# A change to a kernel

A Trainium2 kernel in Tile. Each change is traced through the code before it is run; then its result is given, and at the end why.

## The inputs

The reference program's inputs, by name, type and shape:

~~~text
x: float32 [8, 128, 36, 36]
L0_conv_c0: float32 [1, 128, 1, 1]
L0_conv_w_x: float32 [128, 128, 1, 1]
L0_conv_b_x: float32 [128]
L0_conv_w_qx: float32 [128, 128, 3, 3]
L0_conv_w_qc: float32 [128, 128, 3, 3]
L0_conv_w_kx: float32 [128, 128, 3, 3]
L0_conv_w_kc: float32 [128, 128, 3, 3]
L0_conv_w_vx: float32 [128, 128, 3, 3]
L0_conv_w_vc: float32 [128, 128, 3, 3]
L0_conv_w_z: float32 [128, 256, 1, 1]
L0_conv_b_z: float32 [128]
L0_conv_w_n: float32 [128, 256, 1, 1]
L0_conv_b_n: float32 [128]
L0_conv_w_h: float32 [128, 384, 1, 1]
L0_conv_b_h: float32 [128]
L0_conv_w_o: float32 [128, 128, 1, 1]
L0_conv_b_o: float32 [128]
L1_attn_mask: bool [4, 512]
L1_attn_Wq: float32 [128, 128]
L1_attn_bq: float32 [128]
L1_attn_Wk: float32 [128, 128]
L1_attn_bk: float32 [128]
L1_attn_w: float32 [128]
L1_attn_bw: float32 [1]
L1_ffn_gate_w: float32 [64, 128]
L1_ffn_gate_b: float32 [64]
L1_ffn_weight1: float32 [64, 129, 512]
L1_ffn_weight2: float32 [64, 513, 128]
~~~

## The kernel

This version passes the check below. Parts that the changes do not touch are left out, as marked.

~~~python
from collections import deque
from contextlib import ExitStack
import concourse.bass as bass
import concourse.tile as tile
from concourse import mybir
from concourse.masks import make_identity
from concourse._compat import with_exitstack
F32 = mybir.dt.float32
AF = mybir.ActivationFunctionType
ALU = mybir.AluOpType
AX = mybir.AxisListType
NB, C, H, W = 8, 128, 36, 36
N = H * W
HV, WV = H - 2, W - 2
HW = W // 2
D = HV * WV
CH = 432
NCH = N // CH
RC = H // NCH
T = 108
NT = N // T
TPC = CH // T
KT = [(j, min(128, N - j)) for j in range(0, N, 128)]
NKT = len(KT)
REM = KT[-1][1]
DT = 116
DTILES = [(o, min(DT, D - o)) for o in range(0, D, DT)]
NDT = len(DTILES)
KROWS = [(0, 12), (12, 11), (23, 11)]
G = 32
E, HID, O = 64, 512, 128
NHC = HID // 128
EG = 4
NGR = E // EG
NF = 8
FIVES = 4 * 5 * (NF // 2)
SLOTS = []
for m in range(NF // 2):
    for i in range(2):
        half = (m + i) % 2
        SLOTS.append((m, [slice(64 * half + 32 * h, 64 * half + 32 * h + 32) for h in range(2)]))
    SLOTS.append((NF // 2 + m, [slice(64 * h, 64 * h + 64) for h in range(2)]))
NP = len(SLOTS)
IN_TURN = [m + i for m in range(NF // 2) for i in (0, NF // 2)]
LAG = 3
SHIFT = 6.5
DVE_PAIRS = (1, 4, 7, 10)
MORE_PAIRS = (3, 9)
TURNS = (2, 5, 8, 11)
NEXT_AT = {k: IN_TURN[i : i + 2] for k, i in zip(TURNS, (1, 3, 5, 7))}
PACE = 400
HALVES = [slice(0, 64), slice(64, 128)]
REM_BANKS = [[(q + i, rows) for i in range(2) for rows in HALVES] for q in (0, 2)]
REM_BANKS.append([(NF // 2 + i, slice(0, 128)) for i in range(4)])
REM_SLOTS = [REM_BANKS[:2], REM_BANKS[2:]]
@with_exitstack
# ... lines 57 to 84 left out
):
    nc = tc.nc
    mm = nc.tensor.matmul
    ctx.enter_context(tc.manual_schedule())
    const = ctx.enter_context(tc.tile_pool(name="const", bufs=1))
    small = ctx.enter_context(tc.tile_pool(name="small", bufs=3))
    dram = ctx.enter_context(
        tc.tile_pool(name="dram", bufs=1, space=bass.MemoryType.DRAM)
    )
    def loaded(ap, name, pool=const, tag=None):
        t = pool.tile(list(ap.shape), F32, tag=tag or name, name=name)
        nc.sync.dma_start(t, ap)
        return t
    kd = [dram.tile([NKT, 128, NF * 128], F32, tag=f"kd{b % 2}", name=f"kd{b}") for b in range(NB)]
    tokd = [dram.tile([N, C], F32, tag=f"tokd{b % 2}", name=f"tokd{b}") for b in range(NB)]
    t2d = [dram.tile([C, N], F32, tag=f"t2d{b}", name=f"t2d{b}") for b in range(NB)]
    gd = [dram.tile([E, N], F32, tag=f"gd{b}", name=f"gd{b}") for b in range(NB)]
    pooled_s = const.tile([128, E * NB + 32 - NB], F32, tag="pooled", name="pooled")
    nc.gpsimd.memset(pooled_s[:, E * NB :], 0.0)
    pooled = pooled_s[:, : E * NB].rearrange("p (e b) -> p e b", b=NB)
    ident = const.tile([128, 128], F32, tag="ident", name="ident")
    make_identity(nc, ident)
    with ExitStack() as loop, ExitStack() as score:
        def pool(name, bufs, stack=loop, side="left", space=bass.MemoryType.SB):
            return stack.enter_context(
                tc.tile_pool(name=name, bufs=bufs, side=side, space=space)
            )
        big = pool("big", 8, ctx)
        etp = pool("etp", NKT + 1, ctx)
        one = pool("one", 1, ctx)
        chunks = pool("chunks", 8)
        two = pool("two", 2)
        kfp = pool("kfp", 3, score, "right")
        kstp = pool("kstp", 3, score, "right")
        qfp = pool("qfp", NF + 1, score, "right")
        lp = pool("lp", 2, score, "right")
        rpp = pool("rpp", 3, score, "right")
        acc = pool("acc", 2, score, "right")
        ps_d = pool("ps_d", 2, score, "right", bass.MemoryType.PSUM)
        ps_n = pool("ps_n", 4, space=bass.MemoryType.PSUM)
        def big_tile(name):
            return big.tile([128, NT * 128], F32, tag="big", name=name)
        def chunk_tile(name):
            return chunks.tile([128, CH], F32, tag="chunk", name=name)
        def aux(name):
            return ps_n.tile([128, 512], F32, tag="n", name=name)
        xs = {}
        def load_x(b):
            xs[b] = big_tile(f"x{b}")
            nc.sync.dma_start(xs[b][:, :N], x[b])
        raw_taps, turned_taps = {}, {}
        def load_raw_taps(w, name):
            h = big_tile(name)[:, : 12 * C].rearrange("p (y j c) -> p y j c", y=3, j=4)
            g = w.rearrange("i (y x) o -> i y x o", x=3)
            g1 = chunk_tile("g1")[:, : 3 * C].rearrange("p (y c) -> p y c", y=3)
            nc.sync.dma_start(h[:, :, 0, :], g[:, :, 0, :])
            nc.sync.dma_start(h[:, :, 3, :], g[:, :, 2, :])
            nc.sync.dma_start(g1, g[:, :, 1, :])
            raw_taps[name] = (h, g1)
# ... lines 144 to 146 left out
        load_raw_taps(w_k, "wk_t")
        w_in = [loaded(w, "w_in", chunks, "chunk") for w in (wq1, wk1)]
        load_raw_taps(w_v, "wv_t")
        load_raw_taps(w_q, "wq_t")
# ... lines 151 to 158 left out
        bw_s = const.tile([128, 1], F32, tag="bw", name="bw_s")
        nc.sync.dma_start(bw_s, bw.to_broadcast([128, 1]))
        gw_s = loaded(gate_w, "gate_w")
        gb_s = loaded(gate_b, "gate_b")
        eps = const.tile([128, 1], F32, tag="eps", name="eps")
        nc.gpsimd.memset(eps, 1e-5)
        ones = const.tile([128, 128], F32, tag="ones", name="ones")
        nc.gpsimd.memset(ones, 1.0)
        gavg = const.tile([C, C], F32, tag="gavg", name="gavg")
        gavg3 = gavg.rearrange("p (g r) -> p g r", r=C // G)
# ... lines 169 to 177 left out
        pairs = const.tile([128, 2, 2], F32, tag="pairs", name="pairs")
# ... lines 179 to 183 left out
        by_key = const.tile([128, 2, REM], F32, tag="by_key", name="by_key")
        for s in range(2):
            nc.vector.tensor_reduce(
                by_key[:, s, :], ident.rearrange("p (b m) -> p m b", m=REM), AX.X, ALU.add
            )
        xpad = one.tile([C, H + 2, W + 2], F32, tag="xpad", name="xpad")
        nc.gpsimd.memset(xpad, 0.0)
        xwin = one.tile([C, 4, (H + 2) * HW], F32, tag="xwin", name="xwin")
        for r in (0, H + 1):
            nc.gpsimd.memset(xwin[:, :, r * HW : (r + 1) * HW], 0.0)
        hb = const.tile([C, 1], F32, tag="hb", name="hb")
        def context():
# ... lines 196 to 202 left out
            vc = small.tile([C, 1], F32, tag="vc", name="vc")
# ... lines 204 to 209 left out
        LNEXP = "natural_log_exp_and_others"
        nc.scalar.preload_act_table_set(LNEXP)
        def rsqrt(dst, var):
            nc.scalar.activation(dst, var, AF.Ln, bias=eps[: var.shape[0]])
            nc.scalar.activation(dst, dst, AF.Exp, scale=-0.5)
        TAKE = (False, 0)
        def step(rest=1):
            return (False, rest)
        def matmuls(rest=0):
            return (True, rest)
        behind = [0]
        def bmm(out, lhsT, rhs, **kw):
            behind[0] += max(out.free_size(), 128) + 20
            mm(out, lhsT, rhs, **kw)
        def turned_to(out, in_, identity):
            behind[0] += 148
            nc.tensor.transpose(out, in_, identity)
# ... lines 227 to 249 left out
        def turn_taps(name, eng):
            h, g1 = raw_taps[name]
            half = chunk_tile("half")[:, : 3 * C].rearrange("p (y c) -> p y c", y=3)
            eng.tensor_add(half, h[:, :, 0, :], h[:, :, 3, :])
            eng.tensor_scalar(half, half, 0.5, None, ALU.mult)
            eng.tensor_scalar(g1, g1, 0.5, None, ALU.mult)
            eng.tensor_add(h[:, :, 1, :], half, g1)
            eng.tensor_sub(h[:, :, 2, :], half, g1)
            turned_taps[name] = dram.tile([C, 12 * C], F32, tag=name, name=f"{name}_d")
            nc.sync.dma_start(turned_taps[name], h.rearrange("p y j c -> p (y j c)"))
        def load_taps(name):
            if name in raw_taps:
                return raw_taps.pop(name)[0]
            t = big_tile(name)[:, : 12 * C]
            nc.sync.dma_start(t, turned_taps[name])
            return t.rearrange("p (y j c) -> p y j c", y=3, j=4)
        taps = {}
        def normal(b):
# ... lines 268 to 273 left out
            st = small.tile([C, NCH, 6], F32, tag="gn_st", name="gn_st")
# ... lines 275 to 277 left out
            mv = small.tile([C, 2], F32, tag="gn_mv", name="gn_mv")
# ... lines 279 to 283 left out
            gm = small.tile([C, 1], F32, tag="gm", name="gm")
            nc.vector.tensor_copy(gm, pm[:, :1])
            dev = small.tile([C, 1], F32, tag="dev", name="dev")
# ... lines 287 to 294 left out
            rs = small.tile([C, 1], F32, tag="gn_rs", name="gn_rs")
# ... lines 296 to 305 left out
            bxn = small.tile([C, 1], F32, tag="bxn", name="bxn")
# ... lines 307 to 327 left out
        def grid(t, width):
            return t.rearrange("p (a b) -> p a b", b=width)
        def conv_keys(b):
            k = convolved["k"] = big_tile("k0")
            if b == 0:
                taps["k"] = load_taps("wk_t")
            for r0, nr in KROWS:
                yield from conv_turns(
                    taps["k"], (r0, nr), 1, grid(k[:, r0 * WV : (r0 + nr) * WV], WV), True
                )
        def tanh_parts(h):
            def exp():
                nc.scalar.activation(h, h, AF.Exp, scale=2.0)
            def log():
                nc.scalar.activation(h, h, AF.Ln, bias=ones[:, 0:1])
            def share():
                nc.scalar.activation(h, h, AF.Exp, scale=-1.0)
                nc.gpsimd.tensor_scalar(h, h, -2.0, 1.0, ALU.mult, ALU.add)
            return exp, log, share
# ... lines 347 to 390 left out
                def total(j):
                    n = DTILES[j][1]
                    of = ex[0] if j == 1 else tot
                    nc.gpsimd.tensor_add(tot[:n], of[:n], ex[j][:n])
# ... lines 395 to 458 left out
        def signs():
            sign = big_tile("sign")[:, : NF * 128]
            nc.gpsimd.memset(sign, 0.0)
            for n, first, half in ((5, 0, sign[:, : NF * 64]), (6, FIVES, sign[:, NF * 64 :])):
                groups = NF * 64 >> n
                for r in range(n):
                    v = half.rearrange("p (g h b l) -> p g h b l", g=groups, b=2, l=2**r)
                    for bit, value in ((0, -1.0), (1, 1.0)):
                        w = v[:, :, :, bit, :]
# ... lines 468 to 472 left out
            return sign
        feat = {}
        def features(sign):
            for name, wt_s in zip(("a_q", "a_k"), w_in):
                tp = aux("w_t")
                nc.tensor.transpose(tp[:, :C], wt_s, ident)
                yield
                wT = chunk_tile("wT")[:, :C]
                nc.vector.tensor_copy(wT, tp[:, :C])
                yield
                a = const.tile([C, NF * 128], F32, tag=name, name=name)
                for o in range(0, NF * 128, 512):
                    pa = aux("pa")
                    mm(pa, wT, sign[:, o : o + 512], start=True, stop=True)
                    yield
                    nc.vector.tensor_copy(a[:, o : o + 512], pa)
                feat[name] = a
            wb = small.tile([128, 2], F32, tag="wb", name="wb")
            nc.vector.tensor_copy(wb[:, 0:1], w1_s)
            nc.vector.tensor_add(wb[:, 1:2], bq_s, bk_s)
            yield
            pcs = aux("pcs")
            for q in range(NF):
                mm(pcs[:, 2 * q : 2 * q + 2], sign[:, q * 128 : (q + 1) * 128], wb,
                   start=True, stop=True)
            yield
            cs_s = const.tile([128, NF], F32, tag="cs", name="cs_s")
            fb_s = const.tile([128, NF], F32, tag="fb", name="fb_s")
            pcs2 = pcs[:, : 2 * NF].rearrange("p (q t) -> p q t", t=2)
            nc.vector.tensor_copy(cs_s, pcs2[:, :, 0])
            nc.vector.tensor_scalar(fb_s, pcs2[:, :, 1], -SHIFT, None, ALU.add)
            absw = small.tile([128, 1], F32, tag="absw", name="absw")
            nc.vector.tensor_scalar(absw, w1_s, -1.0, None, ALU.mult)
            nc.vector.tensor_tensor(absw, absw, w1_s, ALU.max)
            yield
            psw = aux("psw")
            mm(psw[:, :1], ones, absw, start=True, stop=True)
            yield
            eb_s = const.tile([128, 1], F32, tag="eb", name="eb_s")
            nc.vector.tensor_sub(eb_s, bw_s, psw[:, :1])
            feat.update(cs_s=cs_s, fb_s=fb_s, eb_s=eb_s)
        prepared, made = {}, set()
        def tokens(b):
            r = xs.pop(b)
            tok = big_tile("tok")[:, : NKT * C].rearrange("p (t c) -> p t c", c=C)
            st = small.tile([128, NKT, 6], F32, tag="ln_st", name="ln_st")
            mv = small.tile([128, NKT, 2], F32, tag="ln_mv", name="ln_mv")
            nc.gpsimd.memset(mv, 1.0)
            yield matmuls(2)
            for g in range(0, NKT, 4):
                tp = aux("tpl")
                some = list(range(g, min(g + 4, NKT)))
                for t in some:
                    o, n = KT[t]
                    turned_to(
                        tp[:n, (t - g) * C : (t - g + 1) * C], r[:, o : o + n], ident
                    )
                yield TAKE
                full = sum(KT[t][1] == 128 for t in some)
                nc.vector.tensor_copy(
                    tok[:, g : g + full, :],
                    tp[:, : full * C].rearrange("p (t c) -> p t c", c=C),
                )
                for t in some[full:]:
                    n = KT[t][1]
                    nc.vector.tensor_copy(tok[:n, t, :], tp[:n, (t - g) * C : (t - g + 1) * C])
                yield matmuls()
            full = N // 128
# ... lines 541 to 545 left out
            for t, (o, n) in enumerate(KT):
                nc.vector.bn_stats(st[:n, t, :], tok[:n, t, :])
                nc.vector.bn_aggr(mv[:n, t, :], st[:n, t, :])
                if t % 2 == 1:
                    yield step()
            yield step(1)
            rs = small.tile([128, NKT], F32, tag="ln_rs", name="ln_rs")
            rsqrt(rs, mv[:, :, 1])
            xh = big_tile("xh")[:, : NKT * (C + 1)].rearrange("p (t c) -> p t c", c=C + 1)
            nc.gpsimd.memset(xh[:, :, C : C + 1], 1.0)
            yield matmuls(1)
            for g in range(0, NKT, 2):
                tp = aux("tpn")
                some = list(range(g, min(g + 2, NKT)))
                for t in some:
                    o, n = KT[t]
                    turned_to(tp[:n, (t - g) * C : (t - g + 1) * C], r[:, o : o + n], ident)
                yield TAKE
                behind[0] += 250 * len(some)
                for t in some:
                    n = KT[t][1]
                    nc.vector.tensor_scalar(
                        xh[:n, t, :C], tp[:n, (t - g) * C : (t - g + 1) * C],
                        mv[:n, t, 0:1], rs[:n, t : t + 1], ALU.subtract, ALU.mult,
                    )
                yield matmuls()
            xT = big_tile("xT")[:, :N]
            yield matmuls(2)
            for g in range(0, NKT, 4):
                tp = aux("tpc")
                some = list(range(g, min(g + 4, NKT)))
                for t in some:
                    o, n = KT[t]
                    turned_to(
                        tp[:, (t - g) * 128 : (t - g) * 128 + n], xh[:n, t, :C], ident[:n, :n]
                    )
                yield TAKE
                lo, hi = KT[g][0], KT[some[-1]][0] + KT[some[-1]][1]
                nc.vector.tensor_copy(xT[:, lo:hi], tp[:, : hi - lo])
                yield matmuls()
            xr = two.tile([128, C + 1], F32, tag="xr", name="xr")
            for i in range(TPC):
                nc.sync.dma_start(xr[32 * i : 32 * i + REM], xh[:REM, NKT - 1, :])
            prepared[b] = (xh, xT, xr)
        def first_tokens(c, hp):
            r = xs[0][:, :N]
            if c == 0:
                xh = big_tile("xh")[:, : NKT * (C + 1)].rearrange("p (t c) -> p t c", c=C + 1)
                nc.gpsimd.memset(xh[:, :, C : C + 1], 1.0)
                xr = two.tile([128, C + 1], F32, tag="xr", name="xr")
                prepared[0] = (xh, big_tile("xT")[:, :N], xr)
            xh, xT, xr = prepared[0]
            cols = slice(c * CH, (c + 1) * CH)
            for part in tanh_parts(hp[:, cols]):
                yield step(1)
                part()
            yield matmuls(2)
            po = aux("po0")
            bmm(po[:, :CH], wo_s, hp[:, cols], start=True, stop=True)
            yield TAKE
            nc.vector.scalar_tensor_tensor(
                r[:, cols], po[:, :CH], bo_s, r[:, cols], ALU.add, ALU.add
            )
            yield matmuls(1)
            for some in ([(0, 1, 2)], [(3, 4, 5)], [(6, 7, 8), (9, 10)])[c]:
                tp = aux("tpl")
                for i, t in enumerate(some):
                    o, n = KT[t]
                    turned_to(tp[:n, i * C : (i + 1) * C], r[:, o : o + n], ident)
                yield TAKE
                tok = chunk_tile("tok")[:, : 3 * C].rearrange("p (t c) -> p t c", c=C)
                st = small.tile([128, 3, 6], F32, tag="ln_st", name="ln_st")
                mv = small.tile([128, 3, 2], F32, tag="ln_mv", name="ln_mv")
                full = sum(KT[t][1] == 128 for t in some)
                if full < len(some):
                    nc.vector.memset(mv, 1.0)
                nc.vector.tensor_copy(
                    tok[:, :full, :], tp[:, : full * C].rearrange("p (t c) -> p t c", c=C)
# ... lines 624 to 633 left out
                for i, t in enumerate(some):
                    n = KT[t][1]
                    nc.vector.bn_stats(st[:n, i, :], tok[:n, i, :])
                    nc.vector.bn_aggr(mv[:n, i, :], st[:n, i, :])
                yield step(1)
                rs = small.tile([128, 3], F32, tag="ln_rs", name="ln_rs")[:, : len(some)]
                rsqrt(rs, mv[:, : len(some), 1])
                yield step(1)
                for i, t in enumerate(some):
                    n = KT[t][1]
                    nc.vector.tensor_scalar(
                        xh[:n, t, :C], tok[:n, i, :], mv[:n, i, 0:1], rs[:n, i : i + 1],
                        ALU.subtract, ALU.mult,
                    )
                yield matmuls(1)
# ... lines 649 to 660 left out
        def keys(b, tiles):
            xT = prepared[b][1]
            yield matmuls(1)
            for t in tiles:
                o, n = KT[t]
                first = (b, t) == (0, order[0])
                if first:
                    kf_of[0] = kfp.tile([128, NF, 128], F32, tag="kf", name="kf")
                for q0 in (0, NF // 2):
# ... lines 670 to 677 left out
                    else:
                        ks = kstp.tile([128, NF // 2, 128], F32, tag="ks", name="ks")
# ... lines 680 to 693 left out
        def query_block(b, c, q, qf):
            xT = prepared[b][1]
            pq = aux("pq1")
            bmm(pq[:, :CH], feat["a_q"][:, q * 128 : (q + 1) * 128], xT[:, c * CH : (c + 1) * CH],
               start=True, stop=True)
            yield TAKE
            nc.scalar.activation(qf[:, 0, :], pq[:, :CH], AF.Exp, bias=feat["fb_s"][:, q : q + 1])
            nc.gpsimd.tensor_scalar(
                qf[:, 1, :], qf[:, 0, :], feat["cs_s"][:, q : q + 1], None, ALU.mult
            )
            yield matmuls()
        attended = {}
        early = {}
        def attend_early(b, c, es):
            xh, _, xr = prepared[b]
            held = [chunk_tile("sums") for _ in range(TPC // 2)]
            for i in range(TPC):
                at = (i % 2) * (C + 1)
                sums = early[i] = held[i // 2][:T, at : at + C + 1]
                for some in (order[:5], order[6 : NKT - 2] + order[5:6]):
# ... lines 714 to 716 left out
                    if some[0] == order[0]:
                        nc.vector.tensor_copy(sums, pa)
                    else:
                        nc.vector.tensor_add(sums, pa, sums)
                    yield matmuls()
        def weigh(pa, i, some, es, xh, xr):
            for j in some:
                if j < NKT - 1:
                    e, v = es[j][:, i * T : (i + 1) * T], xh[:, j, :]
                else:
                    rows = slice(32 * i, 32 * i + REM)
                    e, v = es[j][rows, :T], xr[rows]
                bmm(pa, e, v, start=(j == some[0]), stop=(j == some[-1]))
        def attend(b, c, es):
            xh, _, xr = prepared[b]
            if c == 0:
                t2 = big_tile("t2").rearrange("p (t c) -> p t c", c=128)
                mv = two.tile([T, NT, 2], F32, tag="t2_mv", name="t2_mv")
                attended[b] = (t2, mv)
            t2, mv = attended[b]
            own = range(c * TPC, (c + 1) * TPC)
            for at in own:
                nc.sync.dma_start(t2[:T, at, :], tokd[b][at * T : (at + 1) * T])
            for i, at in enumerate(own):
                if i in early:
                    parts, sums = (order[NKT - 2 :],), early[i]
                else:
                    parts = (range(6), range(6, NKT))
                    sums = two.tile([T, C + 1], F32, tag="sums", name="sums")
# ... lines 746 to 753 left out
                inv = small.tile([T, 1], F32, tag="inv", name="inv")
                nc.vector.reciprocal(inv, pa[:, C : C + 1])
                nc.vector.scalar_tensor_tensor(
                    t2[:T, at, :], pa[:, :C], inv, t2[:T, at, :], ALU.mult, ALU.add
                )
                st = small.tile([T, 6], F32, tag="t2_st", name="t2_st")
                nc.vector.bn_stats(st, t2[:T, at, :])
                nc.vector.bn_aggr(mv[:, at, :], st)
                yield matmuls()
            if c == NCH - 1:
                prepared.pop(b)
            if b == NB - 1:
                yield from gate_logits(b, [c])
        def gating(b):
            yield from gate_logits(b, range(NCH))
            yield from gate_tokens(b)
        logits = {}
        def gate_logits(b, chunks):
            t2, mv = attended[b]
            if b not in logits:
                logits[b] = (
                    big_tile("probs")[:E, :N],
                    small.tile([E, NCH], F32, tag="mx", name="mx"),
                )
            pr, mx = logits[b]
            tiles = range(chunks[0] * TPC, (chunks[-1] + 1) * TPC)
            yield step(2)
            rs = small.tile([T, len(tiles)], F32, tag="t2_rs", name="t2_rs")
            rsqrt(rs, mv[:, tiles[0] : tiles[-1] + 1, 1])
            yield matmuls()
            def turned(c, name):
                tp = aux("tp2")
                for j in range(TPC):
                    turned_to(tp[:, j * T : (j + 1) * T], t2[:T, c * TPC + j, :], ident[:T, :T])
                return tp, chunk_tile(name)
            for c in chunks:
                tp, tt = turned(c, "t2T")
                yield TAKE
                nc.vector.tensor_copy(tt, tp[:, :CH])
                nc.sync.dma_start(t2d[b][:, c * CH : (c + 1) * CH], tt)
                yield matmuls(1)
                for j0 in range(0, TPC, 2):
                    tp = aux("tp3")
                    for j in (j0, j0 + 1):
                        turned_to(tp[:T, j * C : (j + 1) * C], tt[:, j * T : (j + 1) * T], ident)
                    yield TAKE
                    behind[0] += 500
                    for j in (j0, j0 + 1):
                        t = c * TPC + j
                        nc.vector.tensor_scalar(
                            t2[:T, t, :], tp[:T, j * C : (j + 1) * C],
                            mv[:, t, 0:1], rs[:, t - tiles[0] : t - tiles[0] + 1],
                            ALU.subtract, ALU.mult,
                        )
                    yield matmuls()
            for c in chunks:
                tp, xc = turned(c, "xc")
                yield TAKE
                nc.vector.tensor_copy(xc, tp[:, :CH])
                yield matmuls(2)
                pg = aux("pg")
                bmm(pg[:E, :CH], gw_s, xc, start=True, stop=True)
                yield TAKE
                nc.vector.tensor_scalar(
                    pr[:, c * CH : (c + 1) * CH], pg[:E, :CH], gb_s, None, ALU.add, ALU.max,
                    accum_out=mx[:, c : c + 1],
                )
                yield matmuls()
        def gate_tokens(b):
            t2, _ = attended.pop(b)
            pr, mx = logits.pop(b)
            nm = small.tile([E, 1], F32, tag="nm", name="nm")
            yield step()
            nc.vector.tensor_reduce(nm, mx, AX.X, ALU.max, negate=True)
            yield step(2)
            top = small.tile([E, 8], F32, tag="top", name="top")
            inv = small.tile([E, 1], F32, tag="ginv", name="ginv")
            tot = small.tile([E, NCH], F32, tag="tot", name="tot")
            gt = big_tile("gt")[:E, :N]
            if b == NB - 1:
                nc.scalar.activation(pr, pr, AF.Exp, bias=nm, accum_out=tot[:, 0:1])
                nc.vector.reciprocal(inv, tot[:, 0:1])
                nc.scalar.activation(pr, pr, AF.Copy, scale=inv)
                nc.vector.max(out=top, in_=pr)
                nc.vector.match_replace(out=gt, in_to_replace=top, in_values=pr, imm_value=0.0)
                nc.vector.tensor_sub(gt, pr, gt)
            else:
                parts = [slice(c * CH, (c + 1) * CH) for c in range(NCH)]
                tops = gt[:, : NCH * 8].rearrange("p (c k) -> p c k", k=8)
                for c, cols in enumerate(parts):
                    nc.scalar.activation(
                        pr[:, cols], pr[:, cols], AF.Exp, bias=nm, accum_out=tot[:, c : c + 1]
                    )
                    yield step()
                yield step()
                nc.vector.tensor_reduce(inv, tot, AX.X, ALU.add)
                nc.vector.reciprocal(inv, inv)
                for cols in parts:
                    yield step()
                    nc.gpsimd.tensor_scalar(pr[:, cols], pr[:, cols], inv, None, ALU.mult)
                for c, cols in enumerate(parts):
                    yield step()
                    nc.vector.max(out=tops[:, c, :], in_=pr[:, cols])
                nc.vector.max(out=top, in_=gt[:, : NCH * 8])
                yield step()
                nc.vector.match_replace(out=gt, in_to_replace=top, in_values=pr, imm_value=0.0)
                for cols in parts:
                    yield step()
                    nc.gpsimd.tensor_sub(gt[:, cols], pr[:, cols], gt[:, cols])
            nc.sync.dma_start(gd[b], gt)
            yield matmuls(3)
            half = NT // 2
            gT = []
            for g in range(2):
                tp = aux("tpg")
                for j in range(half):
                    t = g * half + j
                    turned_to(
                        tp[:T, j * E : (j + 1) * E], gt[:, t * T : (t + 1) * T], ident[:E, :E]
                    )
                yield TAKE
                gT.append(chunk_tile("gT")[:T, : half * E].rearrange("p (t e) -> p t e", e=E))
                nc.vector.tensor_copy(
                    gT[g], tp[:T, : half * E].rearrange("p (t e) -> p t e", e=E)
                )
                yield matmuls(g)
            pp = aux("ppool")
            for t in range(NT):
                bmm(pp[:, :E], t2[:T, t, :], gT[t // half][:, t % half, :],
                    start=(t == 0), stop=(t == NT - 1))
            yield TAKE
            nc.vector.tensor_copy(pooled[:, :, b], pp[:, :E])
            yield matmuls()
        res = []
        w1s, w2s, ffn_bias = {}, {}, []
        def first_weights():
            t = one.tile(list(xwin.shape), F32, tag="xwin", name="w0").rearrange(
                "p j n -> p (j n)"
            )
            w1s[0] = t[:, : EG * HID].rearrange("p (e h) -> p e h", e=EG)
            nc.sync.dma_start(w1s[0], weight1[:EG, :128, :].rearrange("e d h -> d e h"))
            b1_s = t[:E, EG * HID : (EG + 1) * HID]
            nc.sync.dma_start(b1_s, weight1[:, 128, :])
            b2_s = t[:, (EG + 1) * HID : (EG + 1) * HID + O]
            for h in range(2):
                nc.sync.dma_start(b2_s[E * h : E * (h + 1)], weight2[:, HID, :])
            ffn_bias.extend((b1_s, b2_s))
        def residuals(n):
            for b in range(n):
                res.append(big_tile("res")[:, :N])
                nc.sync.dma_start(res[b], t2d[b])
                yield step()
        def drain(*gens):
            for g in gens:
                for _ in g:
                    pass
        order = list(range(NKT - 1))
        order.insert(5, NKT - 1)
        units = [(b, c, j) for b in range(NB) for c in range(NCH) for j in order]
        slots = []
        for u, (b, c, j) in enumerate(units):
            slots += [(u, k) for k in range(len(REM_SLOTS) if j == NKT - 1 else NP)]
        kf_of, qf_of, lq_of, live = {}, {}, {}, {}
        def banks(u, k):
            return 2 if units[u][2] < NKT - 1 else len(REM_SLOTS[k])
        group_of, ends = [], set()
        for p, (u, k) in enumerate(slots):
            rem = units[u][2] == NKT - 1
            alone = not rem and k % 3 == 0
            first = alone or (k == 0 if rem else k % 3 == 1)
            group_of.append((p, 0) if first else (group_of[-1][0], banks(u, k - 1)))
            if alone or not first:
                ends.add(p)
        def prefetch(u):
            if u < len(units) and u not in kf_of:
                b, c, j = units[u]
                assert (b, j) in made
                n = 128 if j < NKT - 1 else 32
                kf = kfp.tile([128, NF, 128], F32, tag="kf", name="kf")
                nc.sync.dma_start(
                    kf[:, :, :n], kd[b][j].rearrange("p (q t) -> p q t", t=128)[:, :, :n]
                )
                kf_of[u] = kf
        def new_block(b, c, q):
            qf = qfp.tile([128, 2, CH], F32, tag="qf", name="qf")
            qf_of[b, c, q] = qf
            return query_block(b, c, q, qf)
# ... lines 941 to 953 left out
        def denominators(p):
# ... lines 955 to 957 left out
            d = ps_d.tile([128, 2, 512], F32, tag="d", name="d")
# ... lines 959 to 961 left out
            if g == p:
                alone = p in ends
                lq_of[g] = lp.tile(
# ... lines 965 to 971 left out
        def numerators(p):
            ns = [ps_n.tile([128, 512], F32, tag="n", name="n") for _ in range(banks(*slots[p]))]
            products(*slots[p], 1, ns)
            return [ps[:, :CH] for ps in ns]
        def ends_chunk(u):
            return units[u][2] == order[-1]
        def ending(u):
            return nc.vector if u == len(units) - 1 else nc.gpsimd
        def terms(p, ns):
# ... lines 981 to 985 left out
            if not rem and (k in DVE_PAIRS or k in MORE_PAIRS and ends_chunk(u)):
                if k == DVE_PAIRS[0]:
                    live["d"] = acc.tile([128, CH], F32, tag="accd", name="accd")
# ... lines 989 to 996 left out
            else:
                rp = rpp.tile([128, 2, CH], F32, tag="rp", name="rp")
# ... lines 999 to 1004 left out
                elif k == 2:
                    live["p"] = acc.tile([128, 2, CH], F32, tag="accp", name="accp")
# ... lines 1007 to 1011 left out
        def sums(u):
            s = live.pop("p")
            ending(u).tensor_add(s[:, 0, :], s[:, 0, :], s[:, 1, :])
            d = live.pop("d")
            ending(u).tensor_add(d, s[:, 0, :], d)
            return d
        es = {}
        def exps(p, u, d):
            b, c, j = units[u]
            while urgent and (b, c) != (0, 0) and len(es.get((b, c), ())) == 1:
                urgent.run(p)
            e = etp.tile([128, CH], F32, tag="e", name="e")
            nc.scalar.activation(e[:, : d.shape[-1]], d, AF.Exp, bias=feat["eb_s"])
            es.setdefault((b, c), {})[j] = e
            if (b, c) == (NB - 1, NCH - 1) and len(es[b, c]) == NKT - 2:
                urgent.append(attend_early(b, c, es[b, c]))
            if len(es[b, c]) == NKT:
                urgent.append(attend(b, c, es.pop((b, c))))
        def rem_scores(p, u, rps):
            yield matmuls()
            ps = aux("rem")
            for h, rp in enumerate(rps):
                for i in range(TPC):
                    mm(ps[32 * i : 32 * i + 32, :T], by_key.rearrange("p x m -> p (x m)"),
                       rp[:, i * T : (i + 1) * T], start=(h == 0), stop=(h == len(rps) - 1))
            behind[0] += 3 * (T + 20)
            yield TAKE
            exps(p + 2, u, ps[:, :T])
            yield matmuls()
        class Lane(deque):
            wants_matmuls, ready = True, 0
            def run(self, p):
                says = next(self[0], None)
                if says is None:
                    self.popleft()
                self.wants_matmuls, rest = says or (True, 0)
                self.ready = p + rest
            def due(self, p, wants_matmuls):
                return self and self.wants_matmuls == wants_matmuls and self.ready <= p
        first_of_all, urgent, gates, background = lanes = [Lane() for _ in range(4)]
        balance = [0]
        def take_turns(p, k):
            for lane in lanes:
                if lane.due(p, False) and (k not in DVE_PAIRS or lane is first_of_all):
                    lane.run(p)
        def matmul_turn(p, turn, among):
            balance[0] = min(balance[0] + PACE, 3 * PACE)
            while turn:
                for lane in among:
                    paced = balance[0] < 0
                    if lane is not first_of_all and paced or lane is gates and urgent:
                        continue
                    if lane.due(p, True):
                        break
                else:
                    return
                before = behind[0]
                lane.run(p)
                while lane.due(p, False):
                    lane.run(p)
                balance[0] -= behind[0] - before
        drain(normal(0))
        for name in ("wv_t", "wq_t"):
# ... lines 1075 to 1078 left out
        def first_chunk_done(c, hp):
            if c == NCH - 1:
                urgent.append(first_tokens(c, hp))
                return
            aside.append(first_tokens(c, hp))
            if c == 1:
                aside.append(keys(0, order[:1]))
                aside.extend(new_block(0, 0, q) for q in IN_TURN[:4])
        rest = 0
        for i, _ in enumerate(layer0(0)):
            if rest > 0 or i <= 24 or not aside:
                rest -= 1
                continue
            says = next(aside[0], 0)
            if says == 0:
                aside.popleft()
            elif says is not None:
                rest = 2 * says[1]
        left = list(aside)
# ... lines 1098 to 1106 left out
        urgent.appendleft(keys(0, order[3:5]))
        urgent.append(keys(0, order[5:]))
        pending = deque()
        for p, (u, k) in enumerate(slots):
            b, c, j = units[u]
            rem = j == NKT - 1
            if k == 0:
                prefetch(u + 2)
                if c == 0 and j == 1:
                    if b > 0:
                        gates.append(gating(b - 1))
                    if b == NB - 1:
                        gates.append(residuals(4))
                        first_weights()
                    if b + 1 < NB:
                        background.extend(
                            (normal(b + 1), conv_keys(b + 1), layer0(b + 1), tokens(b + 1),
# ... lines 1124 to 1128 left out
            terms(p, ns)
            if pending and pending[0][0] <= p:
                exps(p, *pending.popleft()[1:])
            last = p + 1 == len(slots) or slots[p + 1][0] != u
            if j == order[-1] and u + 1 < len(units):
                for q in NEXT_AT.get(k, ()):
                    first_of_all.append(new_block(*units[u + 1][:2], q))
            elif j == order[-2] and last and u + 2 < len(units):
                first_of_all.append(new_block(*units[u + 2][:2], IN_TURN[0]))
            behind_rem = k == 0 and u > 0 and units[u - 1][2] == NKT - 1
            matmul_turn(
                p, k == 1 if rem else k in TURNS or behind_rem,
                lanes[:1] if behind_rem else lanes,
            )
            if last and rem:
                first_of_all.append(rem_scores(p, u, live.pop("rem")))
            elif last:
                pending.append((p + 7, u, sums(u)))
        while pending:
            exps(p, *pending.popleft()[1:])
        take_turns(len(slots), 0)
        assert not first_of_all and not gates and not background
        score.close()
        wts = ctx.enter_context(
            tc.tile_pool(name="wts", bufs=10, side="right", reuse_waits="tile")
        )
        hidp = ctx.enter_context(tc.tile_pool(name="hidp", bufs=2, side="right"))
        ps_last = ctx.enter_context(
            tc.tile_pool(name="ps_last", bufs=4, side="right", space=bass.MemoryType.PSUM)
        )
        to_load = deque()
        for g in range(1, NGR + 2):
            if g < NGR:
                to_load.append((w1s, g))
            if g >= 2:
                to_load.append((w2s, g - 2))
        def load_next():
            of, g = to_load.popleft()
            es = slice(g * EG, (g + 1) * EG)
            of[g] = wts.tile([128, EG, HID], F32, tag="w", name="w")
            if of is w1s:
                nc.sync.dma_start(of[g], weight1[es, :128, :].rearrange("e d h -> d e h"))
            else:
                nc.sync.dma_start(
                    of[g], weight2[es, :HID, :].rearrange("e (p c) o -> p e (c o)", c=NHC)
                )
        urgent.run(len(slots))
        for _ in range(10):
            load_next()
        b1_s, b2_s = ffn_bias
        drain(*urgent)
        gates = [[etp.tile([128, CH], F32, tag="e", name="gates") for _ in range(NCH)]
                 for _ in range(NB // 2)]
        def load_gates(b):
            half = slice(E * (b % 2), E * (b % 2) + E)
            for c in range(NCH):
                nc.sync.dma_start(gates[b // 2][c][half], gd[b][:, c * CH : (c + 1) * CH])
        for b in range(NB - 1):
            load_gates(b)
        res.append(big_tile("res")[:, :N])
        nc.sync.dma_start(res[4], t2d[4])
        drain(gate_tokens(NB - 1))
    last = ctx.enter_context(tc.tile_pool(name="last", bufs=1))
    ends_p = ctx.enter_context(tc.tile_pool(name="ends", bufs=2))
    ps_more = ctx.enter_context(
        tc.tile_pool(name="ps_more", bufs=4, space=bass.MemoryType.PSUM)
    )
    def aux(name, of=ps_last):
        return of.tile([128, 512], F32, tag="aux", name=name)
    for b in range(len(res), NB):
        res.append(big_tile("res")[:, :N])
        nc.sync.dma_start(res[b], t2d[b])
    load_gates(NB - 1)
    by_image = last.tile([O, NB, E], F32, tag="by_image", name="by_image")
    hidden, hidden_t, outs = {}, {}, deque()
    def inner(g):
        ph = aux("phid")
        of_group = ident[:E, g * EG : (g + 1) * EG].rearrange("p (q x) -> p q x", x=1)
        which = hidp.tile([E, EG * 32], F32, tag="which", name="which")
        nc.gpsimd.tensor_copy(
            which.rearrange("p (q x) -> p q x", q=EG), of_group.to_broadcast([E, EG, 32])
        )
        mm(ph, which, b1_s, start=True, stop=False)
        for q in range(EG):
            o = (g * EG + q) * NB
            mm(ph[32 * q : 32 * q + 32, :], pooled_s[:, o : o + 32], w1s[g][:, q, :],
               start=False, stop=True)
        x = hidp.tile([128, HID], F32, tag="hid", name="hid")
        nc.scalar.activation(x, ph, AF.Gelu)
        hidden[g] = x
    def turned(g):
        x = hidden.pop(g)
        pt = aux("phT", ps_more)
        for c in range(NHC):
            nc.tensor.transpose(pt[:, c * 128 : (c + 1) * 128], x[:, c::NHC], ident)
        xt = hidp.tile([128, NHC, 128], F32, tag="hidT", name="hidT")
        nc.vector.tensor_copy(xt.rearrange("p c b -> p (c b)"), pt)
        hidden_t[g] = xt
    def outer(g):
        xt = hidden_t.pop(g)
        po = aux("pout")[:, :O]
        for c in range(NHC):
            for q in range(EG):
                mm(po[32 * q : 32 * q + 32, :], xt[:, c, 32 * q : 32 * q + 32],
                   w2s[g][:, q, c * O : (c + 1) * O],
                   start=(c == 0), stop=(c == NHC - 1))
        of_group = ends_p.tile([128, O], F32, tag="outs", name="outs")
        nc.vector.tensor_copy(of_group, po)
        outs.append((g, of_group))
    def sort_outs():
        g, of_group = outs.popleft()
        pt = aux("poT", ps_more)[:, :128]
        nc.tensor.transpose(pt, of_group, ident)
        nc.vector.tensor_copy(
            by_image[:, :, g * EG : (g + 1) * EG].rearrange("o b q -> o q b"),
            pt.rearrange("o (q x) -> o q x", q=EG)[:, :, :NB],
        )
    for g in range(NGR + 2):
# ... lines 1247 to 1250 left out
        if 0 <= g - 1 < NGR:
            turned(g - 1)
        if len(outs) > 1 or g == NGR + 1:
            sort_outs()
        for _ in range(min(1 + (g >= 2), len(to_load))):
# ... lines 1256 to 1259 left out
    for h in range(NB // 2):
# ... lines 1261 to 1264 left out
        eos.append(last.tile([128, O], F32, tag=f"eo{h}", name="eo"))
        nc.vector.tensor_add(eos[h], pt, b2_s)
    for h in range(NB // 2):
        for c in range(NCH):
# ... lines 1269 to 1273 left out
            for i in range(2):
                r = res[2 * h + i][:, cols]
                if i == 1 and c < NCH - 1:
                    held = ends_p.tile([128, CH], F32, tag="held", name="held")
# ... lines 1278 to 1283 left out
def kernel(**inputs):
# ... lines 1285 to 1290 left out
    def taps(w):
        return w.transpose(1, 2, 3, 0).reshape(C, 9, C)
    def column(v):
        return v.reshape(-1, 1)
# ... lines 1295 to 1325 left out
    for name, v in laid.items():
        v = _np.ascontiguousarray(v)
        arrays[f"in_{name}_dram"] = v
        args.append(
            nc.dram_tensor(
# ... lines 1331 to 1333 left out
    args.append(nc.dram_tensor("out_0_dram", (NB, C, N), F32, kind="ExternalOutput").ap())
# ... lines 1335 to 1339 left out
~~~

## The check

Each version is built for the chip and then run in the instruction-level simulator with its race detector on. The run must end, and the outputs must be finite and agree with the reference within bounds. A version can fail by a data race, a semaphore race, a deadlock, NaN or inf, wrong values, a read of memory that it has not written, or a refusal by the build. The simulator fills memory that was never written with NaN and refuses most reads of bytes that still belong to an earlier tile. Tile gives a tile its slot at its first write; tiles of one tag take their slots in the order in which the code first writes them, while other ready work may be reordered; a deadlock over slots is found when the kernel is built.

## Change 1, to the kernel above

~~~diff
--- before.py
+++ after.py
@@ -114,12 +114,12 @@
         one = pool("one", 1, ctx)
         chunks = pool("chunks", 8)
         two = pool("two", 2)
+        acc = pool("acc", 2, score, "right")
+        rpp = pool("rpp", 3, score, "right")
+        lp = pool("lp", 2, score, "right")
+        qfp = pool("qfp", NF + 1, score, "right")
         kfp = pool("kfp", 3, score, "right")
         kstp = pool("kstp", 3, score, "right")
-        qfp = pool("qfp", NF + 1, score, "right")
-        lp = pool("lp", 2, score, "right")
-        rpp = pool("rpp", 3, score, "right")
-        acc = pool("acc", 2, score, "right")
         ps_d = pool("ps_d", 2, score, "right", bass.MemoryType.PSUM)
         ps_n = pool("ps_n", 4, space=bass.MemoryType.PSUM)
         def big_tile(name):
@@ -528,6 +528,7 @@
                         tp[:n, (t - g) * C : (t - g + 1) * C], r[:, o : o + n], ident
                     )
                 yield TAKE
+                behind[0] += 400
                 full = sum(KT[t][1] == 128 for t in some)
                 nc.vector.tensor_copy(
                     tok[:, g : g + full, :],
@@ -580,6 +581,7 @@
                         tp[:, (t - g) * 128 : (t - g) * 128 + n], xh[:n, t, :C], ident[:n, :n]
                     )
                 yield TAKE
+                behind[0] += 400
                 lo, hi = KT[g][0], KT[some[-1]][0] + KT[some[-1]][1]
                 nc.vector.tensor_copy(xT[:, lo:hi], tp[:, : hi - lo])
                 yield matmuls()
@@ -772,7 +774,7 @@
             t2, mv = attended[b]
             if b not in logits:
                 logits[b] = (
-                    big_tile("probs")[:E, :N],
+                    big_tile("probs")[:E],
                     small.tile([E, NCH], F32, tag="mx", name="mx"),
                 )
             pr, mx = logits[b]
@@ -786,13 +788,20 @@
                 for j in range(TPC):
                     turned_to(tp[:, j * T : (j + 1) * T], t2[:T, c * TPC + j, :], ident[:T, :T])
                 return tp, chunk_tile(name)
+            at_end = b == NB - 1 and chunks[-1] == NCH - 1
             for c in chunks:
                 tp, tt = turned(c, "t2T")
                 yield TAKE
+                if at_end:
+                    for t in tiles:
+                        nc.vector.tensor_scalar(
+                            t2[:T, t, :], t2[:T, t, :], mv[:, t, 0:1],
+                            rs[:, t - tiles[0] : t - tiles[0] + 1], ALU.subtract, ALU.mult,
+                        )
                 nc.vector.tensor_copy(tt, tp[:, :CH])
                 nc.sync.dma_start(t2d[b][:, c * CH : (c + 1) * CH], tt)
                 yield matmuls(1)
-                for j0 in range(0, TPC, 2):
+                for j0 in () if at_end else range(0, TPC, 2):
                     tp = aux("tp3")
                     for j in (j0, j0 + 1):
                         turned_to(tp[:T, j * C : (j + 1) * C], tt[:, j * T : (j + 1) * T], ident)
@@ -818,25 +827,42 @@
                     pr[:, c * CH : (c + 1) * CH], pg[:E, :CH], gb_s, None, ALU.add, ALU.max,
                     accum_out=mx[:, c : c + 1],
                 )
+                if b == NB - 1:
+                    nc.vector.max(
+                        out=pr[:, N + 8 * c : N + 8 * c + 8], in_=pr[:, c * CH : (c + 1) * CH]
+                    )
                 yield matmuls()
+        def keep_awake(n):
+            ps = aux("idle")
+            for i in range(n):
+                mm(ps, ones, feat["a_k"][:, :512], start=True, stop=True)
         def gate_tokens(b):
             t2, _ = attended.pop(b)
-            pr, mx = logits.pop(b)
+            scores, mx = logits.pop(b)
+            pr = scores[:, :N]
             nm = small.tile([E, 1], F32, tag="nm", name="nm")
             yield step()
             nc.vector.tensor_reduce(nm, mx, AX.X, ALU.max, negate=True)
             yield step(2)
             top = small.tile([E, 8], F32, tag="top", name="top")
             inv = small.tile([E, 1], F32, tag="ginv", name="ginv")
+            if b == NB - 1:
+                each = chunk_tile("each")[:E, :E]
             tot = small.tile([E, NCH], F32, tag="tot", name="tot")
             gt = big_tile("gt")[:E, :N]
             if b == NB - 1:
-                nc.scalar.activation(pr, pr, AF.Exp, bias=nm, accum_out=tot[:, 0:1])
+                keep_awake(6)
+                nc.vector.max(out=top, in_=scores[:, N : N + 8 * NCH])
+                nc.vector.match_replace(out=gt, in_to_replace=top, in_values=pr, imm_value=-1e30)
+                all_of = big_tile("all")[:E, :N]
+                nc.scalar.activation(all_of, pr, AF.Exp, bias=nm, accum_out=tot[:, 0:1])
                 nc.vector.reciprocal(inv, tot[:, 0:1])
-                nc.scalar.activation(pr, pr, AF.Copy, scale=inv)
-                nc.vector.max(out=top, in_=pr)
-                nc.vector.match_replace(out=gt, in_to_replace=top, in_values=pr, imm_value=0.0)
-                nc.vector.tensor_sub(gt, pr, gt)
+                nc.vector.tensor_scalar(each, ident[:E, :E], inv, None, ALU.mult)
+                for g in range(2):
+                    cols = slice(g * N // 2, (g + 1) * N // 2)
+                    nc.scalar.activation(gt[:, cols], gt[:, cols], AF.Exp, bias=nm)
+                    nc.vector.tensor_sub(gt[:, cols], all_of[:, cols], gt[:, cols])
+                nc.scalar.activation(all_of, gt, AF.Copy, scale=inv)
             else:
                 parts = [slice(c * CH, (c + 1) * CH) for c in range(NCH)]
                 tops = gt[:, : NCH * 8].rearrange("p (c k) -> p c k", k=8)
@@ -860,10 +886,15 @@
                 for cols in parts:
                     yield step()
                     nc.gpsimd.tensor_sub(gt[:, cols], pr[:, cols], gt[:, cols])
-            nc.sync.dma_start(gd[b], gt)
+            nc.sync.dma_start(gd[b], all_of if b == NB - 1 else gt)
             yield matmuls(3)
             half = NT // 2
             gT = []
+            if b == NB - 1:
+                ps = aux("each")
+                mm(ps[:T, :E], ones[:E, :T], each, start=True, stop=True)
+                shares = chunk_tile("shares")[:T, :E].rearrange("p (x e) -> p x e", x=1)
+                nc.vector.tensor_copy(shares[:, 0, :], ps[:T, :E])
             for g in range(2):
                 tp = aux("tpg")
                 for j in range(half):
@@ -873,9 +904,11 @@
                     )
                 yield TAKE
                 gT.append(chunk_tile("gT")[:T, : half * E].rearrange("p (t e) -> p t e", e=E))
-                nc.vector.tensor_copy(
-                    gT[g], tp[:T, : half * E].rearrange("p (t e) -> p t e", e=E)
-                )
+                turned_gt = tp[:T, : half * E].rearrange("p (t e) -> p t e", e=E)
+                if b == NB - 1:
+                    nc.vector.tensor_mul(gT[g], turned_gt, shares.to_broadcast([T, half, E]))
+                else:
+                    nc.vector.tensor_copy(gT[g], turned_gt)
                 yield matmuls(g)
             pp = aux("ppool")
             for t in range(NT):
@@ -1137,7 +1170,7 @@
                 first_of_all.append(new_block(*units[u + 2][:2], IN_TURN[0]))
             behind_rem = k == 0 and u > 0 and units[u - 1][2] == NKT - 1
             matmul_turn(
-                p, k == 1 if rem else k in TURNS or behind_rem,
+                p, not rem and (k in TURNS or behind_rem),
                 lanes[:1] if behind_rem else lanes,
             )
             if last and rem:
@@ -1172,6 +1205,7 @@
                 nc.sync.dma_start(
                     of[g], weight2[es, :HID, :].rearrange("e (p c) o -> p e (c o)", c=NHC)
                 )
+        keep_awake(4)
         urgent.run(len(slots))
         for _ in range(10):
             load_next()
@@ -1185,8 +1219,6 @@
                 nc.sync.dma_start(gates[b // 2][c][half], gd[b][:, c * CH : (c + 1) * CH])
         for b in range(NB - 1):
             load_gates(b)
-        res.append(big_tile("res")[:, :N])
-        nc.sync.dma_start(res[4], t2d[4])
         drain(gate_tokens(NB - 1))
     last = ctx.enter_context(tc.tile_pool(name="last", bufs=1))
     ends_p = ctx.enter_context(tc.tile_pool(name="ends", bufs=2))
~~~

### Trace

1. Hunks in order.
 - Right-side SBUF pools are reordered: `acc`, `rpp`, `lp`, `qfp`, then `kfp`, `kstp`. Sizes and bufs are the same.
 - `behind[0] += 400` is added twice in `tokens`; it is a Python pacing number.
 - `probs` keeps its whole 1536 columns (tag `big`).
 - `gate_logits` gets `at_end`: in-place normalization of `t2`, no `tp3` loop, and for image 7 a `vector.max` into columns N+8c.
 - `keep_awake` is new: one `n` bank, matmuls whose result is not read.
 - `gate_tokens(7)` is rewritten: `each`, `shares` (tag `chunk`), `all` (tag `big`), halved Exp, and `gd[7]` fed from `all_of`.
 - `matmul_turn` gives no turn on remainder units.
 - `keep_awake(4)` is added after `score.close()`, and the early `res[4]` load is removed.

2. Pool order. Does anything depend on which right-side pool comes first? All of them are entered on `score` and closed together by `score.close()`. The later `wts` pool (10 tiles of 4·512·4 = 8192 bytes) now lies over other old tiles, perhaps `acc` and `rpp`. The last reads of those come from `terms`, `sums` and the `while pending: exps(...)` loop, all emitted before `score.close()` and `load_next()`. None of them needs a later DMA, so the weight loads wait only on earlier work. `reuse_waits="tile"` is unchanged.

3. Pacing. Each slot adds `PACE` = 400, capped at 1200. A chunk has 10·12 + 2 = 122 slots. Turns fall at k = 2, 5, 8, 11, three slots apart, so ordinary units waste no credit as long as matmul work is due at each turn. Around the remainder, two slots give 800; then k = 0, 1, 2 of the next unit reach the cap, so about 800 is lost per chunk, 2400 per image. `tokens` has three `tpl` groups and three `tpc` groups (g = 0, 4, 8), so it costs another 2400. Out of 3·122·400 = 146400, that is about 3 percent.

4. Can the delay break `assert (b, j) in made`, or the final assertion that `first_of_all`, `gates` and `background` are empty? The cost of `conv_turns`, `layer0` and `keys` is partly left out, so the total cannot be formed. What is printed: skipping a turn on the remainder withholds one among 41 per chunk, and a turn runs generators until credit is negative. This remains a possible but small risk.

5. Does the remainder still receive what it needs? `rem_scores` is appended to `first_of_all` when the remainder ends and runs at the next unit's k = 0 through `behind_rem` with `lanes[:1]`. That unit is j = 5, not a remainder, so `not rem and (...)` is true there. The query blocks are queued at `order[-1]` and `order[-2]`, whose own turns remain. `first_of_all` is unpaced.

6. `probs` width. `big_tile` is NT·128 = 1536 wide and the new columns end at N + 24 = 1320. For image 7, c = 0, 1, 2 write `pr[:, N + 8*c : N + 8*c + 8]`, covering 1296 to 1319 without a hole. `gate_tokens` reads `scores[:, N : N + 8 * NCH]`, exactly these. For the other images `pr = scores[:, :N]` restores the old view and the extra columns are not read.

7. `at_end`. For b = 7, c = 2, `tiles` is range(8, 12) and `rs` has four columns. `turned` first transposes the raw `t2` into `tp`; then `t2[:T, t, :]` is normalized in place with `mv[:, t, 0:1]` and `rs[:, t - 8]`. Is `t2d` now normalized by mistake? No: `tt` is copied from `tp`, which the earlier transposes filled. Tile tracks the transpose's read before the VectorE write. `chunks` holds one c, so the normalization runs once. The second loop then transposes normalized `t2`, as the `tp3` path supplied before. Chunks 0 and 1 were normalized by their own calls, where `chunks[-1]` is 0 or 1.

8. `keep_awake`. `aux` is rebound later in the same function, to a `ps_last` version; both calls are inside the `with`, before that rebinding. Operands: `ones` [128, 128], `feat["a_k"]` columns 0 to 511, output one 512-column bank. That fits the one-bank rule in the Trainium skill's PSUM page. Nothing reads the tile, and each matmul starts afresh, so written-bits do not matter. `ps_n` has four slots; at `keep_awake(4)` the numerators have been consumed by `terms` and only the head of `urgent` can be suspended. The `pa` lines of `attend` are left out. The head works one query tile at a time, so a free slot for a bank is expected.

9. `big` slots at the end. While `gate_tokens(7)` runs, live tiles are `t2`, `probs` and `res` 0 to 3: six. `xT` ended with the last query blocks; `xh` ended with the drained `attend`. `gt` makes seven and `all` eight. Before, `res[4]` was the eighth; with it removed the count is exactly 8 of 8. Does `res[4]` still get loaded? `for b in range(len(res), NB)` now begins at 4 and loads four tiles, after `t2`, `probs`, `gt` and `all` have had their last readers emitted. Four leave, four enter, so there is no cycle.

10. Gate arithmetic. `top` is the top eight of three per-chunk top eights, hence the top eight of the row. `match_replace` puts -1e30 on these in `gt`. `all_of` = Exp(pr + nm) with its sum in `tot[:, 0:1]`. Each half (0 to 647, 648 to 1295) of `gt` becomes Exp(gt + nm): zero at the top eight, and elsewhere the same input and function as `all_of`. So `all_of - gt` is exactly zero off the top eight and the exponential on them. -1e30 is finite and the Exp of it saturates to 0, so no NaN follows.

11. Scaling. `all_of` is then rewritten as `gt` times `inv`, after both subtractions have read it, and goes to `gd[7]`. `pr` is no longer overwritten, and no later line needs it scaled. For pooling, `gt` is unscaled, so each transposed column e needs `inv[e]`. `each` is the diagonal of `inv`; `ones[:E, :T]` as lhsT and `each` as rhs give a [108, 64] product whose column e is `inv[e]` on every partition. `shares` holds that, and the multiply yields the probability. The formula agrees with the old one.

12. Operands. `tensor_mul(gT[g], turned_gt, shares.to_broadcast(...))` has one PSUM input and one SBUF input; the PSUM page allows at most one from PSUM. The shape is [108, 6, 64] with the size-1 middle axis broadcast, the same call as `of_group.to_broadcast` on another axis. `each` is written by VectorE before the matmul reads it. The `chunk` tag holds `each`, `shares` and two `gT`, below eight; the early `sums` ended with `attend`.

13. Weighing. Nothing certain was found. The residual risks are the pacing assertions, whose total cannot be formed, and the exactly full `big` pool. The riskiest new access is `all`, which takes the eighth slot; the removal of `res.append(big_tile("res")[:, :N])` before `drain(gate_tokens(NB - 1))` closes it. The forecast is a pass.

Verdict before the run: it passes the check (chance of passing: 83 in 100).

### Result

The version passed the check.

## Why change 1 passed

A near version deadlocked:

~~~text
DeadlockException: Deadlock detected!
Tile which_52598 (needed by I-52599, InstTensorCopy from kernel.py::1242) is waiting for a slot of tag 'which' (without tag= or offset=, a tile's tag is its name) of pool 'hidp' (bufs=2); all of that tag's slots are held by which_52567, which_52579.
Tile all_52498 (needed by I-52499, InstActivation from kernel.py::858) is waiting for a slot of tag 'big' of pool 'big' (bufs=8); all of that tag's slots are held by gt_52488, probs_49002, res_48074, res_48076, res_48105, res_48120, res_52480, t2_48702.
If the tiles on a line above must be live at the same time, raise bufs= for their tag or give some of them another tag.
[cut]
~~~

From that version to this one:

~~~diff
--- before.py
+++ after.py
@@ -1220,6 +1220,4 @@
         for b in range(NB - 1):
             load_gates(b)
-        res.append(big_tile("res")[:, :N])
-        nc.sync.dma_start(res[4], t2d[4])
         drain(gate_tokens(NB - 1))
     last = ctx.enter_context(tc.tile_pool(name="last", bufs=1))
~~~

The place most likely to break is the `big` tag, with `bufs=8`. In `gate_tokens(NB - 1)` this change adds `all_of = big_tile("all")[:E, :N]` while `gt` is still needed, because each half runs `nc.vector.tensor_sub(gt[:, cols], all_of[:, cols], gt[:, cols])`. Live then are `t2`, `probs`, the four tiles of `residuals(4)`, `gt` and `all`: eight of eight.

The near version keeps `res.append(big_tile("res")[:, :N])` and the load of `t2d[4]` before `drain(gate_tokens(NB - 1))`. Its message lists the holders: `gt`, `probs`, five `res` tiles and `t2`, with `all` waiting for a slot. No holder can leave first. `gt` has readers behind the write of `all`, `probs` is read by that write itself, `t2` is read by the pooling matmuls after it, and the `res` tiles are read in the final output loop. The message's `which` line is most likely a consequence: the later groups' tiles wait in `hidp` because the matmuls that read the earlier ones stand behind those of `gate_tokens(NB - 1)` in the order that `manual_schedule` fixes.

Removing those two lines lets `all` take the eighth slot. `for b in range(len(res), NB)` then starts at 4, so `res[4]` is still loaded, after the last readers of `gt`, `all`, `probs` and `t2` in program order. The rule, eight slots per tag each held until the tile's last access, comes from the code and the message.

On a chip. No chip run of this version is shown, and a pass in the simulator leaves that open.

The trace in hindsight. The forecast was right, and step 9 decided it: its six live tiles plus `gt` match the message's holders once the fifth `res` is taken away, and `all` is the tile that waits there.

Step 3's 6·400 = 2400 for `tokens` holds for every image but 0, which uses `first_tokens`, and its 122 slots and 146400 recount correctly. Step 3 is false in "about 800 is lost per chunk, 2400 per image": it leaves out the 3·(108 + 20) = 384 that `rem_scores` charges at k = 0 of the next unit, so at most about 400 is lost per chunk, 1200 per image, and the total is nearer 2.5 percent than 3.

Step 4 left the pacing assertions open because `layer0`, `conv_turns` and `keys` are partly left out; the pass settles them for this version. Step 8's "a free slot for a bank is expected" rested on unprinted lines of `attend`, and the pass settles that at build time too.

To carry over. When a change adds a tile to a tag near the end of a kernel, count the tiles of that tag live at its first write, prefetched ones included whose readers come much later, against `bufs`.
